# PE warm-up work at kernel start: order and extent of the PSUM touch matmuls, plus extra transposes in the first row turn

A Trainium2 kernel in Tile, reviewed for correctness before it was run.

## The reference

~~~python
import numpy as np
import jax
import jax.numpy as jnp
def _softmax(x, axis=-1):
    return jax.nn.softmax(x, axis=axis)
def _gelu(x):
    return jax.nn.gelu(x, approximate=True)
def _silu(x):
    return jax.nn.silu(x)
def _sigmoid(x):
    return jax.nn.sigmoid(x)
def _layernorm(x, axis=-1, eps=1e-05):
    m = jnp.mean(x, axis=axis, keepdims=True)
    v = jnp.var(x, axis=axis, keepdims=True)
    return (x - m) / jnp.sqrt(v + eps)
def _scatter_add(tgt, idx, src, axis=0):
    return tgt.at[idx].add(src)
def _segment_sum(src, seg, n):
    return jax.ops.segment_sum(src, seg, n)
kernel_name = 'mk_cond_resid_d1_seqx_r4_d36b50'
def setup_inputs(seed: int=0):
    np.random.seed(seed)
    _w = jnp.asarray
    def _rec_inputs():
        import jax
        import jax.numpy as jnp
        _rk = jax.random.key(seed)
        x = -0.0005207 + 1.001 * jax.random.normal(jax.random.fold_in(_rk, 1), (8, 512, 256), jnp.float32)
        _lenS = 512 - jax.random.randint(jax.random.fold_in(_rk, 7), (8,), 0, max(1, 512 // 4) + 1, jnp.int32)
        _lenS2 = 512 - jax.random.randint(jax.random.fold_in(_rk, 8), (8,), 0, max(1, 512 // 4) + 1, jnp.int32)
        fside_Bx8_0 = jax.random.uniform(jax.random.fold_in(_rk, 11), (8, 8), jnp.float32, 0.0, 0.556406)
        condB_sharedgateprob = jax.random.uniform(jax.random.fold_in(_rk, 12), (8,), jnp.float32, 0.0, 0.794948)
        return (x, fside_Bx8_0, condB_sharedgateprob)
    x, fside_Bx8_0, condB_sharedgateprob = _rec_inputs()
    def _L0_cond_setup():
        import jax, jax.numpy as jnp
        import numpy as np
        E, B, S, D, F = (8, 2, 256, 256, 1024)
        key = jax.random.key(seed)
        ks = jax.random.split(key, 9)
        sc_d = 1.0 / np.sqrt(D)
        sc_f = 1.0 / np.sqrt(F)
        hidden_states = jax.random.normal(ks[0], (B, S, D), dtype=jnp.float32)
        gating_probs = jax.nn.softmax(jax.random.normal(ks[1], (B, E), dtype=jnp.float32), axis=-1)
        shared_gate_prob = jax.nn.sigmoid(jax.random.normal(ks[2], (B, 1), dtype=jnp.float32))
        Wg = jax.random.normal(ks[3], (E, D, F), dtype=jnp.float32) * sc_d
        Wu = jax.random.normal(ks[4], (E, D, F), dtype=jnp.float32) * sc_d
        Wd = jax.random.normal(ks[5], (E, F, D), dtype=jnp.float32) * sc_f
        Sg = jax.random.normal(ks[6], (D, F), dtype=jnp.float32) * sc_d
        Su = jax.random.normal(ks[7], (D, F), dtype=jnp.float32) * sc_d
        Sd = jax.random.normal(ks[8], (F, D), dtype=jnp.float32) * sc_f
        return {'hidden_states': hidden_states, 'gating_probs': gating_probs, 'shared_gate_prob': shared_gate_prob, 'Wg': Wg, 'Wu': Wu, 'Wd': Wd, 'Sg': Sg, 'Su': Su, 'Sd': Sd}
    _L0_cond_all = _L0_cond_setup()
    _L0_cond_in = {k: v for k, v in _L0_cond_all.items() if k in ('Wg', 'Wu', 'Wd', 'Sg', 'Su', 'Sd')}
    del _L0_cond_all
    return {'x': x, 'fside_Bx8_0': fside_Bx8_0, 'condB_sharedgateprob': condB_sharedgateprob, 'L0_cond_Wg': _L0_cond_in['Wg'], 'L0_cond_Wu': _L0_cond_in['Wu'], 'L0_cond_Wd': _L0_cond_in['Wd'], 'L0_cond_Sg': _L0_cond_in['Sg'], 'L0_cond_Su': _L0_cond_in['Su'], 'L0_cond_Sd': _L0_cond_in['Sd']}
def reference(x, fside_Bx8_0, condB_sharedgateprob, L0_cond_Wg, L0_cond_Wu, L0_cond_Wd, L0_cond_Sg, L0_cond_Su, L0_cond_Sd):
    import jax
    import jax.numpy as jnp
    def _L0_cond_ref(hidden_states, gating_probs, shared_gate_prob, Wg, Wu, Wd, Sg, Su, Sd):
        import jax, jax.numpy as jnp
        import numpy as np
        E, B, S, D, F = (8, 2, 256, 256, 1024)
        h = hidden_states
        g = jnp.einsum('bsd,edf->ebsf', h, Wg)
        u = jnp.einsum('bsd,edf->ebsf', h, Wu)
        expert_outs = jnp.einsum('ebsf,efd->ebsd', jax.nn.silu(g) * u, Wd)
        expert_output = jnp.einsum('be,ebsd->bsd', gating_probs, expert_outs)
        shared = jnp.einsum('bsf,fd->bsd', jax.nn.silu(h @ Sg) * (h @ Su), Sd)
        sg = shared_gate_prob[:, :, None]
        return (1.0 - sg) * expert_output + sg * shared
    x = x + _L0_cond_ref(x, fside_Bx8_0, condB_sharedgateprob[:, None], L0_cond_Wg, L0_cond_Wu, L0_cond_Wd, L0_cond_Sg, L0_cond_Su, L0_cond_Sd)
    return x
~~~

## The kernel before

This version passed the check below.

Parts that the change does not touch are left out, as marked.

~~~python
import re
from contextlib import ExitStack
from functools import partial
import numpy as np
import concourse.bass as bass
import concourse.tile as tile
from concourse import mybir
from concourse.bass import ts
from concourse.masks import make_identity
from concourse._compat import with_exitstack
F32 = mybir.dt.float32
AF = mybir.ActivationFunctionType
ALU = mybir.AluOpType
PSUM = bass.MemoryType.PSUM
class Buf:
    def __init__(self, plan, pool, shape, dtype, name, tag=None, bufs=None, psum=False):
        self.plan, self.pool, self.args = plan, pool, (shape, dtype)
        self.kw = {"name": name, **({"tag": tag} if tag else {}), **({"bufs": bufs} if bufs else {})}
        self.psum, self.name = psum, name
        self.ring = None
        if tag is not None and bufs:
            self.ring = plan.rings.setdefault((id(pool), tag), Ring(bufs))
# ... lines 23 to 37 left out
    def real(self):
        if self.tile is None:
            self.tile = self.pool.tile(*self.args, **self.kw)
# ... lines 41 to 47 left out
class View:
# ... lines 49 to 66 left out
    def rearrange(self, *a, **kw):
# ... lines 68 to 83 left out
        return v
    def unsqueeze(self, *a):
        return self._later("unsqueeze", a, {})
    def to_broadcast(self, *a):
        return self._later("to_broadcast", a, {})
    def size(self):
        n = 1
# ... lines 91 to 144 left out
class Plan:
    AFTER = {"DVE": 35.0, "ACT": 35.0, "POOL": 80.0, "PE": 55.0, "SP": 30.0}
# ... lines 147 to 150 left out
    def add(self, engine, took, hold, call, writes, reads, lock=False, work=None):
        op = Op()
        op.n, op.engine, op.took, op.hold, op.call = len(self.ops), engine, took, hold, call
        op.before, op.after, op.tiles, op.bufs, op.lock, op.work = set(), [], [], set(), lock, work
        for v, write in [(v, True) for v in writes] + [(v, False) for v in reads]:
            buf = v.buf
            op.bufs.add(buf)
# ... lines 158 to 294 left out
class Engine:
    PSUM = {"DVE": (160.0, 1.03, 83.0), "ACT": (164.0, 0.836, 94.0)}
    SBUF = {"DVE": (141.0, 1.043, 83.0), "ACT": (191.0, 0.848, 94.0), "POOL": (186.0, 2.12, 44.0)}
# ... lines 298 to 353 left out
):
    nc = tc.nc
    plan = Plan()
    gp, ve, ac, pe, sp = (
        Engine(plan, name, real)
        for name, real in (
# ... lines 360 to 362 left out
    B, S, D = x.shape
    E, _, F = Wg.shape
    P = 128
    HF = S // 2
    NT = S // P
    NE = E + 1
    NI = 4
    NR = 5
    NH = B // NI
    CI = (0.0, 1.0, -1.0, 2.0)
    SPS = {"01": (1, 0), "02": (0, 2), "12": (1, 2), "03": (3, 0), "13": (3, 1), "23": (3, 2)}
# ... lines 374 to 381 left out
    def pool(name, bufs=1, **kw):
        made = ctx.enter_context(tc.tile_pool(name=name, bufs=bufs, **kw))
# ... lines 384 to 393 left out
    dram = pool("dram", 1, space=bass.MemoryType.DRAM)
    ps_g = pool("ps_g", 3, space=PSUM)
    ps_o = pool("ps_o", 1, space=PSUM)
    raw = const.tile([P, NR, 2, 2, 2, P], F32, name="raw")
    rawd = const.tile([P, NI, 2, 2, P], F32, name="rawd")
    Pt = const.tile([P, 2, 8, HF], F32, name="Pt")
    Dt = const.tile([P, 2, 8, HF], F32, name="Dt")
    NCH = 9
    WB, BB = 5, 5
    sums = const.tile([P, NCH, 4, HF], F32, name="sums")
    ident = const.tile([P, P], F32, name="ident")
    plan.add("POOL", 2000.0, 2000.0, lambda: make_identity(nc, ident.real()), [ident], [])
    coef = const.tile([P, NE, B], F32, name="coef")
    gt = Dt[:, 1, 6, : B * E].rearrange("p (b e) -> p b e", e=E)
    sgt = const.tile([P, B], F32, name="sgt")
# ... lines 409 to 414 left out
    def make_coef():
        rest = const.tile([P, B], F32, name="rest")
# ... lines 417 to 442 left out
    def make_at(u, r):
        tmp = fpool.tile([P, 2, 2, P], F32, tag="w", name=f"at{u.name}_{r}", bufs=WB)
# ... lines 445 to 448 left out
        A = raw[:, slot(u, r), :, 1, s0:]
# ... lines 450 to 453 left out
    def make_ad(u, i):
# ... lines 455 to 458 left out
        if c not in (1.0, -1.0):
            tmp = fpool.tile([P, 2, 2, P], F32, tag="w", name=f"ad{u.name}_{i}", bufs=WB)[:, 0]
# ... lines 461 to 463 left out
    def d_forms(u, key):
        i, j = SPS[key]
        d = CI[i] - CI[j]
        U = dpool.tile([P, 2, P], F32, tag="ud", name=f"ud{u.name}_{key}")
        W = dpool.tile([P, 2, 2, P], F32, tag="wd", name=f"wd{u.name}_{key}")
# ... lines 469 to 505 left out
    def u_form(b):
        b.U = fpool.tile([P, 2, 2, P], F32, tag="u", name=f"u{b.full}")[:, :, : b.n]
        gp.tensor_tensor(b.U, raws(b.rI, 1), raws(b.rJ, 1), ALU.subtract)
    def w_form(b):
        b.W = []
        for n, what in enumerate((b.rI, b.rJ)):
            a = raws(what, 0)
            W = fpool.tile([P, 2, 2, P], F32, tag="w", name=f"w{n}{b.full}", bufs=WB)[:, :, : b.n]
# ... lines 514 to 528 left out
    def b_tiles(b):
        return [fpool.tile([P, S], F32, tag="b", name=f"b{n}{b.full}", bufs=BB) for n in range(2)]
    Y_BANKS = ("po1",) * 6 + ("g0", "g1") * 5
    turned = [0]
    def x_forms(b, v, bb, xt):
        tag = Y_BANKS[turned[0]]
        bank = (ps_g if tag[0] == "g" else ps_o).tile([P, S], F32, tag=tag, name=f"y{b.full}")
# ... lines 536 to 553 left out
    def x_v(b):
        b.v = fpool.tile([P, S], F32, tag="v", name=f"v{b.full}", bufs=3)
# ... lines 556 to 558 left out
        else:
            b.b = b_tiles(b)
            x_forms(b, b.v, b.b, {r: xhub[0, r] for r in range(NI) if (0, r) in xhub})
            to = xs[at] = dram.tile([P, 3, b.n * HF], F32, tag=f"xs{at[0]}_{at[1]}", name=f"xs{at[0]}_{at[1]}")
# ... lines 563 to 571 left out
    def new_bank(m, name):
        return ps_g.tile([P, S], F32, tag=f"g{m}", name=name)
# ... lines 574 to 583 left out
    def products(b, bank, w, rhs, m):
        for n in range(2):
            one = (w[:, n, 0], half(rhs, 0)) if b.kind == "s" else (w[:, m, n], half(rhs, n))
            pe.matmul(half(bank, n), *one, start=False, stop=True, skip_group_check=True)
    def R1(b, m):
        products(b, b.bank1[1 if b.kind == "s" else m], b.U, b.v, m)
# ... lines 590 to 595 left out
    def silu(b, key, at):
        b.sg[key] = spool.tile([P, S], F32, tag="sg", name=f"sg{b.full}{key}")
# ... lines 598 to 606 left out
    def R2(b, m, n):
# ... lines 608 to 621 left out
        if (b.key, n) not in u.h_:
            u.h_[b.key, n] = hpool.tile([P, 4, HF], F32, tag="h", name=f"h{n}_{b.full}")
# ... lines 624 to 627 left out
        else:
            feature(b, n, two(bank), bank, b.ij[0])
            ac.copy(to, two(bank))
            if b.kind == "a":
                u.X[b.key] = xxpool.tile([P, 4, HF], F32, tag="xx", name=f"X{b.key}_{u.name}")
# ... lines 633 to 641 left out
    def x_hub(hub):
        at = hub.u.h, hub.r
        if hub.u.n > 1:
            xhub[at] = xpool.tile([P, 2, S], F32, tag="x", name=f"x{hub.full}")
            sp.dma_start(xhub[at], xd[at])
        hub.x = xhub[at]
    def P_step(hub, m):
        r = hub.r
        bank = hub.bank[m] = new_bank(m, f"cd_{hub.full}_{m}")
        for s in range(2):
            pe.matmul(
                half(bank, s), raw[:, slot(hub.u, r), m, 0, s], half(hub.x[:, 0], s),
                start=s == 0, stop=True, skip_group_check=True,
            )
        ac.copy(Pt[:, m, 2 * r : 2 * r + 2], two(bank))
    def Q_step(hub, m):
        u, r, bank = hub.u, hub.r, hub.bank[m]
        for s in range(2):
            pe.matmul(
                half(bank, s), raw[:, slot(u, r), m, 1, s], half(hub.x[:, 1], s),
                start=False, stop=True, skip_group_check=True,
            )
        if m == 0:
# ... lines 665 to 671 left out
    def tile_of(key):
        acc[key] = apool.tile([P, S], F32, tag=f"acc{key[0]}{key[1]}", name=f"acc{key[0]}{key[1]}_{key[2]}")
# ... lines 674 to 690 left out
    def v_tile(u, key):
        v = vpool.tile([P, S], F32, tag="V", name=f"V{key}_{u.name}")
# ... lines 693 to 704 left out
    def store_V(limit):
        while late and late[0][0] <= limit:
            _, key, u, v = late.pop(0)
            vd[key] = dram.tile([P, S], F32, tag=f"V{key}_{u.n % 2}", name=f"Vd{key}_{u.name}")
# ... lines 709 to 711 left out
    DELAY = {"01": 7, "02": 7, "12": 4, "03": 4, "13": 4, "23": 4}
    BY_DMA = (('02', 0), ('02', 1), ('12', 0), ('12', 1), ('13', 1))
    def make_sums(u, key):
        i, j = SPS[key]
        def both(n, l, t):
            gp.dma_start(
                pick(sums, n, l), t.unsqueeze(1).to_broadcast([P, 2, 4, HF]), accum_op=ALU.add
            )
        todo = []
        for n, (k, l) in enumerate(((i, j), (j, i))):
            t = u.h_[key, n]
            if (key, n) in BY_DMA:
                todo.append((n, (("p", k), ("q", l)), t))
            else:
                todo += [(l, (("q", l),), t), (k, (("p", k),), t)]
        todo.sort(key=lambda job: (job[0], job[1][0][0] == "p"))
        for _, whats, t in todo:
            for what, l in whats:
                if what == "q" and l not in u.cols:
                    u.cols[l] = free_sums.pop(0)
                    if len(whats) > 1:
                        ac.copy(sums[:, u.cols[l]], sums[:, u.rows[l]])
                    else:
                        what = "new"
                if what == "p":
                    at = to = u.rows[l]
                else:
                    to = u.cols[l]
                    at = u.rows[l] if what == "new" else to
            if len(whats) > 1:
                yield whats, partial(both, u.rows[whats[0][1]], u.cols[whats[1][1]], t)
            else:
                yield whats, partial(add, sums[:, to], sums[:, at], t)
    def group(t, g):
        return t[:, 2 * g : 2 * g + 2]
    tails, ending = [0], []
    def d_stage(u, what, key, k, tail):
        if what in "rts":
            i, j = SPS[key]
            d = CI[i] - CI[j]
            if what == "r":
                u.chain[key] = ps_o.tile([P, S], F32, tag=f"po{k}", name=f"ch{key}_{u.name}")
            bank = u.chain[key]
            w, t = {
                "r": (u.Wd[key][:, 0], u.h_[key, 0]),
                "t": (u.Ud[key], u.X.get(key)),
                "s": (u.Wd[key][:, 1], u.h_[key, 1]),
            }[what]
            for g in range(2):
                pe.matmul(
                    two(bank), w[:, g], group(t, g),
                    start=what == "r" and g == 0, stop=True, skip_group_check=True,
                )
                if g == 0:
                    yield
            if what == "r":
                put(("B", j, u.h), bank, 1.0)
                u.V[key] = v_tile(u, key)
            elif what == "t":
                put(("B", i, u.h), bank, -1.0)
            else:
                if tail:
                    ve.tensor_add(u.V[key], u.V[key], bank)
                else:
                    add_V(u, key, u.V[key], bank)
            if what == "s" and u.closes:
                for name, c in ((("b", i, u.h), 1.0 / d), (("b", j, u.h), -1.0 / d), (("B", i, u.h), 1.0)):
                    if tail:
                        ending.append((name, c, u.V[key]))
                    else:
                        put(name, bank, c)
                done.add((u.h, key))
        else:
            i = key
            flush(u, (what, i))
            name = ("b" if what == "p" else "B"), i, u.h
            last = tail and i >= 2
            full = name in acc and (last or what == "p" and not tail)
            if tail:
                bank = ps_g.tile([P, S], F32, tag=f"g{tails[0] % 2}", name=f"{what}{i}_{u.name}")
                tails[0] += 1
            else:
                bank = ps_o.tile([P, S], F32, tag=f"po{k}", name=f"{what}{i}_{u.name}")
            if full:
                ac.copy(bank, acc[name])
            at = u.rows[i] if what == "p" else u.cols[i]
            for g in range(2):
                pe.matmul(
                    two(bank), rawd[:, i, g, 0 if what == "p" else 1], group(sums[:, at], g),
                    start=not full and g == 0, stop=True, skip_group_check=True,
                )
                if g == 0:
                    yield
            if u.e == 3:
                residual(units[u.n + 1].hubs[i].x, i, what, bank)
            if last:
                c, t = [(c, t) for n, c, t in ending if n == name][-1] if (i, what) != (2, "q") else (0.0, None)
                if what == "q":
                    b = acc["b", i, u.h]
                    if t is None:
                        c, t = -CI[i], b
                    else:
                        ve.scalar_tensor_tensor(t, b, -CI[i], t, ALU.mult, ALU.add)
                ve.scalar_tensor_tensor(acc[name], t, c, bank, ALU.mult, ALU.add)
            elif full:
                ac.copy(acc[name], bank)
            else:
                put(name, bank, 1.0)
            free_sums.append(at)
            if u.closes:
                done.add((u.h, what, i))
        if tail and turning:
            turning.pop(0)()
        if u.closes:
            for n in range(NI):
                need = {(u.h, "p", n), (u.h, "q", n)} | {(u.h, k) for k, v in SPS.items() if n in v}
                if need <= done and (u.h, n) not in closed:
                    closed.add((u.h, n))
                    close_row(u.h, n)
        yield
    done, closed = set(), set()
    def residual(xt, r, what, bank):
        main = 1.0 if what == "p" else CI[r]
        if main == 1.0:
            ve.tensor_add(bank, bank, xt[:, 0])
        elif main != 0.0:
            ve.scalar_tensor_tensor(bank, xt[:, 0], main, bank, ALU.mult, ALU.add)
        cs = [cof(r, s) if what == "p" else 1.0 + CI[r] * cof(r, s) for s in range(2)]
        if cs == [1.0, 1.0]:
            ve.tensor_add(bank, bank, xt[:, 1])
            return
        for s, c in enumerate(cs):
            if c != 0.0:
                ve.scalar_tensor_tensor(half(bank, s), half(xt[:, 1], s), c, half(bank, s), ALU.mult, ALU.add)
    def close_row(h, i):
        b, Bt = acc.pop(("b", i, h)), acc.pop(("B", i, h))
        if h + 1 < NH:
            for _ in range(int(abs(CI[i]))):
                gp.tensor_tensor(Bt, Bt, b, ALU.subtract if CI[i] > 0 else ALU.add)
        elif i < 2 and CI[i] != 0.0:
            ve.scalar_tensor_tensor(Bt, b, -CI[i], Bt, ALU.mult, ALU.add)
        if h + 1 < NH:
            t = xpool.tile([P, S // 32, 2, 32], F32, tag="x", name=f"to{h}_{i}")
            for k, a in enumerate((b, Bt)):
                ve.transpose(t[:, :, k], a.rearrange("p (c d) -> p c d", d=32))
            to = out[NI * h + i].rearrange("s (k q d) -> q s k d", k=2, d=32)
            for q in range(4):
                sp.dma_start(to[q], t[ts(q, 32)], run=128)
        elif i >= 2:
            turning.append(partial(turn_out, h, i, b, Bt))
        else:
            t = xpool.tile([P, 2, S], F32, tag="x", name=f"to{h}_{i}")
            to = out[NI * h + i].rearrange("(c r t) d -> r t c d", r=32, t=NT)
            for k, a in enumerate((b, Bt)):
                ve.transpose(t[:, k], a)
                for q in range(4):
                    sp.dma_start(
                        to[:, :, :, ts(4 * k + q, 32)],
                        t[ts(q, 32), k].rearrange("r (t c d) -> r t c d", t=NT, d=32),
                        run=128,
                    )
    turning = []
    def turn_out(h, i, b, Bt):
        t = xpool.tile([P, NT, 2, P], F32, tag="x", name=f"to{h}_{i}")
        for k, a in enumerate((b, Bt)):
            bank = ps_g.tile([P, S], F32, tag=f"g{k}", name=f"to{h}_{i}_{k}")
            at = bank.rearrange("s (t d) -> s t d", t=NT)
            for n in range(NT):
                pe.transpose(at[:, n], a[:, ts(n, P)], ident)
            if k == 0:
                ac.copy(t[:, :, k], at)
            else:
                ve.tensor_copy(t[:, :2, k], at[:, :2])
                ac.copy(t[:, 2:, k], at[:, 2:])
        sp.dma_start(out[NI * h + i].rearrange("(p t) (k d) -> p t k d", t=NT, k=2), t)
    loaded = {}
    def load_rows(b):
        t = loaded[b] = const_rows(b)
        for c in range(2):
            sp.dma_start(
                t[:, 2 * c : 2 * c + 2], x[b].rearrange("(p t) d -> p t d", t=NT)[:, 2 * c : 2 * c + 2, :]
            )
    def const_rows(b):
        return sums[:, 4 + b]
    def turn_rows(r):
        xt = xhub[0, r] = xpool.tile([P, 2, S], F32, tag="x", name=f"x0_{r}")
        for k in (1, 0):
            pt = ps_o.tile([P, S], F32, tag=f"po{k}", name=f"pt{r}_{k}")
            at = pt.rearrange("d (l t h) -> d t h l", l=4, h=32)
            for t in range(NT):
                pe.transpose(at[:, t], loaded[r][:, t, ts(k, P)], ident)
            if k == 1:
                ac.copy(xt[:, 1], pt)
                continue
            for s in range(2):
                c = cof(r, s)
                if c == 0.0:
                    ve.tensor_copy(half(xt[:, 0], s), half(pt, s))
                else:
                    ve.scalar_tensor_tensor(
                        half(xt[:, 0], s), half(xt[:, 1], s), -c, half(pt, s), ALU.mult, ALU.add
                    )
        xd[0, r] = dram.tile([P, 2, S], F32, tag=f"xd0_{r}", name=f"xd0_{r}")
        sp.dma_start(xd[0, r], xt)
    BATCHES = [k + c for k in SPS for c in "ab"] + [f"{r}s" for r in range(NI)]
    def prepare(h):
        for r in range(NI):
            to = xd[h, r] = dram.tile([P, 2, S], F32, tag=f"xd{h}_{r}", name=f"xd{h}_{r}")
            rows = xpool.tile([P, 2, S], F32, tag="x", name=f"xin{h}_{r}")
            at = x[NI * h + r].rearrange("(c r t) d -> r t c d", r=32, t=NT)
            for k in (1, 0):
                for q in range(4):
                    sp.dma_start(
                        rows[ts(q, 32), k].rearrange("r (t c d) -> r t c d", t=NT, d=32),
                        at[:, :, :, ts(4 * k + q, 32)],
                        run=128,
                    )
            yield
            yield
            both = xpool.tile([P, 2, S], F32, tag="x", name=f"xt{h}_{r}")
            ve.transpose(both[:, 1], rows[:, 1])
            yield
            ve.transpose(both[:, 0], rows[:, 0])
            for s in range(2):
                c = cof(r, s)
                if c != 0.0:
                    y, z = half(both[:, 0], s), half(rows[:, 1], s)
                    ac.mul(z, half(both[:, 1], s), -c)
                    gp.tensor_tensor(y, y, z, ALU.add)
            yield
            sp.dma_start(to, both)
            yield
        for name in BATCHES:
            b = Batch(units[NE * h], name)
            to = dram.tile([P, 3, b.n * HF], F32, tag=f"xs{h}_{name}", name=f"xs{h}_{name}")
            at = {}
            for n in sorted({p[0] for q in b.pairs for p in q}):
                at[n] = xpool.tile([P, 2, S], F32, tag="x", name=f"xf{h}_{name}_{n}")
                sp.dma_start(at[n], xd[h, n])
            yield
            yield
            for n in range(b.n):
                (i, si), (j, sj) = b.pairs[n]
                v = half(at[j][:, 0], sj)
                b0, b1 = half(at[j][:, 1], sj), half(at[i][:, 1], si)
                gp.tensor_tensor(v, half(at[i][:, 0], si), v, ALU.subtract)
                ac.mul(v, v, 1.0 / b.d[n])
                gp.tensor_tensor(b0, b0, v, ALU.add)
                gp.tensor_tensor(b1, b1, v, ALU.add)
                for k, t in enumerate((v, b0, b1)):
                    sp.dma_start(half(to[:, k], n), t)
                yield
            xs[h, name] = to
            yield
    def touch_banks():
        zero = const.tile([P, P], mybir.dt.bfloat16, name="zero")
        ve.memset(zero, 0.0)
        warm = const.tile([P, 1], F32, name="warm")
        ac.activation(warm, ident[:, 0:1], AF.Silu)
        for pl, tag, n in ((ps_g, "g0", 3), (ps_g, "g1", 3), (ps_o, "po0", 1), (ps_o, "po1", 1)):
            for k in range(n):
                bank = pl.tile([P, S], F32, tag=tag, name=f"touch{tag}{k}")
                pe.matmul(
                    bank.rearrange("p (n f) -> p n f", f=P), zero,
                    zero.unsqueeze(1).to_broadcast([P, S // P, P]), start=True, stop=True,
                )
    SEQ = "01a 01b h2 02a 2s 02b 12a h3 12b 3s 03a 03b 13a h0' 13b 0s' 23a h1' 23b 1s'".split()
    items = []
    def item(u, what):
        if what[0] == "h":
            hub = Hub(u, int(what[1]))
            u.hubs[hub.r] = hub
            items.append(hub)
        else:
            items.append(Batch(u, what))
    for u in units:
        u.hubs = {}
    for what in ("h0", "0s", "h1", "1s"):
        item(units[0], what)
    for u in units:
        u.first = len(items)
        for what in SEQ:
            if what[-1] == "'":
                if u.n + 1 < len(units):
                    item(units[u.n + 1], what[:-1])
            else:
                item(u, what)
    EVEN = "r23' t23' s23' r01 t01 s01 r02 t02 s02 r03 t03 s03 q0".split()
    ODD = "p1' q1' p2' q2' p3' q3' r12 t12 s12 p0 r13 t13 s13".split()
    PERIOD = 100.0
    stages = []
    for u in units + [None]:
        n = len(units) if u is None else u.n
        for k in range(26):
            what = (EVEN, ODD)[k % 2][k // 2]
            v = n - 1 if what[-1] == "'" else n
            if 0 <= v < len(units) and (u is not None or what[-1] == "'"):
                stages.append((n, k, units[v], what[0], what[1:].rstrip("'")))
    base = {}
    G = [0]
    queue = []
    for n, k, u, what, key in stages:
        queue.append((n, k, u, what, key if what in "rts" else int(key)))
    running = []
    def place(n, k, half_):
        return base[n] + PERIOD / 26 * k + PERIOD / 52 * half_
    LEAD = 2
    def d_events(n, k, u, what, key):
        if what == "r":
            i, j = SPS[key]
            if key == "01":
                load = (0, 1)
            else:
                load = {"02": (2,), "03": (3,)}.get(key, ())
            for i in load:
                make_ad(u, i)
            d_forms(u, key)
    dpos = [0]
    lpos = [0]
    def run_d(limit):
        while True:
            if not running:
                if not queue or queue[0][0] not in base or place(queue[0][0], queue[0][1], 0) > limit:
                    return
                n, k, u, what, key = queue.pop(0)
                running.append((d_stage(u, what, key, k % 2, n == len(units)), n, k))
                next(running[0][0])
                continue
            gen, n, k = running[0]
            if place(n, k, 1) > limit:
                return
            next(gen)
            running.pop()
    AHEAD = {"01": 4}
    def ahead_d(limit):
        while lpos[0] < len(stages):
            n, k, u, what, key = stages[lpos[0]]
            if n not in base or place(n, k, 0) - AHEAD.get(key, 8) > limit:
                return
            d_events(n, k, u, what, key)
            lpos[0] += 1
    loads = []
    for u in units:
        for i, k in ((0, 0), (1, 4), (2, 8), (3, 12)):
            loads.append((u.n, k, u, i))
    cpos = [0]
    def load_ahead(limit):
        while cpos[0] < len(loads):
            n, k, u, i = loads[cpos[0]]
            if n not in base or place(n, k, 0) > limit:
                return
            load_d(u, i)
            cpos[0] += 1
    prep = [None, 0]
    next_job = [0]
    TURN_AT = {0: 1, 4: 2, 5: 3}
    def tick():
        G[0] += 1
        g = G[0]
        load_ahead(g)
        store_V(g)
        ahead_d(g)
        run_d(g)
        if jobs and g >= max(next_job[0], jobs[0][2]):
            jobs.pop(0)[-1]()
            next_job[0] = g + 1.5
        if prep[0] is not None and g >= prep[1]:
            next(prep[0], None)
            prep[1] = g + 7
    def begin(k):
        it = items[k]
        for u in units:
            if u.first == k:
                base[u.n] = G[0]
                if u.n == 1:
                    prep[0] = prepare(1)
        if k in TURN_AT:
            turn_rows(TURN_AT[k])
        if k + 1 < len(items) and items[k + 1].kind == "h":
            make_at(items[k + 1].u, items[k + 1].r)
        if k + 2 < len(items):
            nxt = items[k + 2]
            if nxt.kind == "h":
                x_hub(nxt)
            else:
                u_form(nxt)
                w_form(nxt)
                x_v(nxt)
        if k + 1 < len(items):
            nxt = items[k + 1]
            if nxt.kind != "h":
                x_b(nxt)
                for key, n, r in (("03b", 1, 1), ("13b", 1, 2), ("23b", 1, 3), ("23b", 2, 0)):
                    if nxt.name == key and nxt.u.n + n < len(units):
                        load_raw(units[nxt.u.n + n], r)
    def pre(k, m):
        if k >= len(items):
            return
        it = items[k]
        if it.kind == "h":
            P_step(it, m)
        elif it.kind != "s" or m == 1:
            R1(it, m)
        else:
            return
        tick()
    def seeded(b, m):
        if b is not None and b.kind != "h":
            seed(b, m)
    def opened(b, m):
        if b is not None and b.kind != "h":
            open_other(b, m)
    load_raw(units[0], 0)
    load_gates()
    touch_banks()
    for r in range(NI):
        load_rows(r)
        if r:
            load_raw(units[0], r)
    load_raw(units[1], 0)
    make_coef()
    turn_rows(0)
    make_at(units[0], 0)
    x_hub(items[0])
    u_form(items[1])
    w_form(items[1])
    x_v(items[1])
    for m in range(2):
        P_step(items[0], m)
    for k, it in enumerate(items):
        begin(k)
        nxt, then = (items[k + n] if k + n < len(items) else None for n in (1, 2))
        if it.kind == "h":
            for m in range(2):
                Q_step(it, m)
                tick()
                if k == 0 and m == 0:
                    seeded(nxt, 1)
                pre(k + 1, m)
                opened(nxt, m)
                seeded(then, m)
        else:
            one = it.kind == "s"
            for m in range(2):
                pre(k + 1, m)
                if nxt is not None and nxt.kind == "s":
                    opened(nxt, m)
                if one:
                    opened(nxt, m)
                    R2(it, 1, m)
                    seeded(then, m)
                    tick()
                    continue
                R2(it, m, 0)
                seeded(then, m)
                tick()
                R2(it, m, 1)
                if nxt is not None and nxt.kind != "s":
                    opened(nxt, m)
                tick()
    base[len(units)] = G[0]
    end = G[0]
    while queue or running:
        tick()
    for job in turning:
        job()
    T = mybir.EngineType
# ... lines 1179 to 1181 left out
_INS = [
# ... lines 1183 to 1192 left out
_OUTS = [((8, 512, 256), "float32")]
def kernel(**inputs):
# ... lines 1195 to 1201 left out
    for name in _INS:
        a = _np.ascontiguousarray(inputs[name])
        arrays[f"in_{name}_dram"] = a
        args.append(nc.dram_tensor(f"in_{name}_dram", a.shape, _mybir.dt.from_np(a.dtype), kind="ExternalInput").ap())
    for i, (shape, dtype) in enumerate(_OUTS):
        dt = _mybir.dt.from_np(_np.dtype(dtype))
        args.append(nc.dram_tensor(f"out_{i}_dram", shape, dt, kind="ExternalOutput").ap())
# ... lines 1209 to 1214 left out
~~~

## The change

The change keeps the TensorEngine busy through the start of the kernel, so that its clock is already raised when the first real matmuls arrive. `touch_banks` now touches the `ps_o` banks first and the `ps_g` banks last, then issues four more zero matmuls of decreasing width on the last touched bank. `turn_rows(0)` adds two transposes into a `g1` tile named `busy`, which nobody reads, to fill the wait before the first hub products.

~~~diff
--- before.py
+++ after.py
@@ -910,8 +910,12 @@
                 else:
                     ve.scalar_tensor_tensor(
                         half(xt[:, 0], s), half(xt[:, 1], s), -c, half(pt, s), ALU.mult, ALU.add
                     )
+        if r == 0:
+            bank = ps_g.tile([P, S], F32, tag="g1", name="busy")
+            for n in range(2):
+                pe.transpose(bank[:, ts(n, P)], loaded[r][:, NT - 1, ts(n, P)], ident)
         xd[0, r] = dram.tile([P, 2, S], F32, tag=f"xd0_{r}", name=f"xd0_{r}")
         sp.dma_start(xd[0, r], xt)
     BATCHES = [k + c for k in SPS for c in "ab"] + [f"{r}s" for r in range(NI)]
     def prepare(h):
@@ -967,15 +971,20 @@
         zero = const.tile([P, P], mybir.dt.bfloat16, name="zero")
         ve.memset(zero, 0.0)
         warm = const.tile([P, 1], F32, name="warm")
         ac.activation(warm, ident[:, 0:1], AF.Silu)
-        for pl, tag, n in ((ps_g, "g0", 3), (ps_g, "g1", 3), (ps_o, "po0", 1), (ps_o, "po1", 1)):
+        for pl, tag, n in ((ps_o, "po0", 1), (ps_o, "po1", 1), (ps_g, "g0", 3), (ps_g, "g1", 3)):
             for k in range(n):
                 bank = pl.tile([P, S], F32, tag=tag, name=f"touch{tag}{k}")
                 pe.matmul(
                     bank.rearrange("p (n f) -> p n f", f=P), zero,
                     zero.unsqueeze(1).to_broadcast([P, S // P, P]), start=True, stop=True,
                 )
+        for n in (4, 4, 1, 1):
+            pe.matmul(
+                bank.rearrange("p (n f) -> p n f", f=P)[:, :n], zero,
+                zero.unsqueeze(1).to_broadcast([P, n, P]), start=True, stop=True,
+            )
     SEQ = "01a 01b h2 02a 2s 02b 12a h3 12b 3s 03a 03b 13a h0' 13b 0s' 23a h1' 23b 1s'".split()
     items = []
     def item(u, what):
         if what[0] == "h":
~~~

## The check

The check is the build for the chip, then a run in the instruction-level simulator with its race detector on. The run must end, and the outputs must be finite and agree with the reference within bounds. The ways it can end:

A. it passes
B. a data race: two accesses to the same memory (SBUF, PSUM or DRAM) that nothing orders, a PSUM bank conflict among them
C. a semaphore race: a wait that different increments can meet, or an increment or clear that is not ordered with a wait and can change what the wait sees
D. deadlock or hang: instructions wait on each other for ever, whether the build finds the cycle, the simulator stops, or the run times out
E. NaN or inf turns up in an output or on the way
F. wrong values: finite, but they differ from the reference by more than the check allows
G. a read of memory that was never written or still holds another tile's data, or an access out of bounds
H. the build refuses the kernel: no space, an operand or instruction that the hardware rules do not allow, or a check of the builder such as low-precision accumulation
I. the chip stops the program with an error

## The review, before the run

**PSUM written-bits (highest risk).** The kernel accumulates onto banks that it first fills from another engine. `products` issues every matmul with `start=False, stop=True, skip_group_check=True`; `R1` passes it `b.bank1`, and `seed` prepares that bank. The body of `seed` is not shown. Since `Pt` lives in SBUF and `products` never starts a group, it is almost certainly an ACT or DVE write.

The Trainium skill's PSUM page says that such writes leave the written-bits alone. A matmul without the start flag then adds where the bit is set and overwrites where it is clear. This explains `touch_banks`: one full-width `start=True` matmul per physical bank sets all 512 columns.

The same page says that a starting matmul clears the bits of the whole 2 KiB bank and sets only the columns it writes. `P_step` already depends on this: `start=s == 0` on half 0 must clear half 1 too, or half 1 would add to old data. The version before passed, so the simulator follows the rule.

**The four extra matmuls.** After the reordered loop, `bank` is `touchg12`, the third `g1` slot. `for n in (4, 4, 1, 1)` writes `[:, :n]` with `start=True`. The last one clears 512 columns and sets columns 0–127. Columns 128–511 of that slot are left with clear bits. All four write the same bank, so they cannot be reordered.

**The `busy` tile.** It holds two fp32 transposes into columns 0–127 and 128–255. If each starts its own group, only 128–255 stay set; 256–511 are clear in any case.

**Who gets those slots.** `g1` has three slots. Taken in rotation, before the change:
- `touchg10`, `touchg11`, `touchg12` take slots 0, 1, 2.
- `cd` of hub 0, m=1, takes slot 0.
- The bank of `0s`, from `if k == 0 and m == 0: seeded(nxt, 1)`, takes slot 1, with all bits set.

After the change:
- `busy` takes slot 0.
- `cd` of hub 0, m=1, takes slot 1. Its two halves cover the bank, so it is sound.
- The bank of `0s` takes slot 2, where only columns 0–127 are set.

`R1(b, 1)` then runs `products` on that bank with `start=False`. Columns 128–511 take the product alone and lose the seed from `Pt`. That spoils half of the first half-bank and all of the second. The values are finite, pass through `silu` and the down projection, and reach the output rows of unit 0.

The early `y` tiles are on `po1` (the first six of `Y_BANKS`), so they do not shift the `g1` rotation.

If Tile reuses the newest free slot, `cd` could restore the damaged bank first. If it takes the lowest free one, slot 2 is met later by either a `cd` or a seeded bank. No line guarantees a full-width start before a seed.

**Checked and found safe**
- PSUM space: 3 + 3 + 1 + 1 = 8 banks, and no new tag.
- `ps_o` bits: `turn_rows` already left partial bits on `po0` and `po1`. For unit 0 the first stages on them are `r01` and `r12`, which start over the whole bank.
- `g0`: three full touches, nothing added.
- Reads: `loaded[0][:, NT - 1, ts(n, P)]` is row tile 3 of 4, columns 0–255 of 256, loaded before `turn_rows(0)`. The zero operand is set by `ve.memset`.
- Shapes: `[P, n, P]` matches the sliced bank for n = 4 and 1; at most 512 fp32 columns per matmul.
- Races and semaphores: all new writes are PE writes to tracked tiles, and Tile generates the waits. `busy` has no reader and is released like a touch tile.
- Deadlock: `busy` needs one `g1` slot while only finished touch tiles hold them.
- NaN: a clear bit causes an overwrite with finite data.

**Least trusted place:** the final `n = 1` matmul on `touchg12`, together with the one-slot shift from `busy`, because the next full-width start no longer precedes a seed on that bank.

Chances: A 0.23, B 0.02, C 0.01, D 0.02, E 0.01, F 0.67, G 0.02, H 0.02, I 0.00.

Forecast: F.

## The result

The version gave wrong values.

~~~text
output 0 (8, 512, 256): relative error 2.462e-02 (under 2e-2 is asked for); farthest at (0, 125, 155): -0.5790601372718811 for -1.0914803743362427
~~~

## Why

**The fault.** The change leaves at least one PSUM bank of tag `g1` with part of its written-bits clear, and seeded work on such a bank needs the bits set.

The Trainium skill's PSUM page gives the rule. A starting matmul clears the bits of the whole 2 KiB bank and sets only the columns it writes. ACT and DVE writes change no bits. A matmul without the start flag adds where the bit is set and overwrites where it is clear.

The kernel fills a bank from another engine and then accumulates onto it. The pattern is printed in `d_stage`: `ac.copy(bank, acc[name])`, then matmuls with `start=not full and g == 0`. `products` has the matching half: `start=False, stop=True, skip_group_check=True` on `b.bank1`, after `seed`. The body of `seed` is left out, so its engine is inferred. The touch matmuls set every column's bit once so that this works.

**Order of events.** With the reordered loop, `bank` ends as `touchg12`. The loop `for n in (4, 4, 1, 1)` then writes `[:, :n]` with `start=True`. The last pass sets columns 0–127 and leaves 128–511 clear. In `turn_rows(0)`, `busy` writes only columns 0–255 of a `g1` slot. If a transpose carries the start flag, at least 256–511 are clear there too.

Assume the three slots are taken in turn, and that `seed`, whose body is left out, opens a `g1` bank for m=1. `busy` takes slot 0, the `cd` bank of hub 0 with m=1 takes slot 1, and the `0s` bank from `seeded(nxt, 1)` takes slot 2, which is `touchg12`. Before the change, `0s` had slot 1 with all bits set. Now `R1` overwrites the seed in columns 128–511 with the bare product. The result is finite and wrong.

**Fit with the message.** Hub `r` holds input row `r` of the first half, so a fault in `0s` should show in output row 0, as it does.
- Token 125 is p=31, t=1 in `load_rows`. The rearrangement in `turn_rows` sends it to l=3, h=7, which is column 3·128 + 32 + 7 = 423.
- `close_row` agrees: 125 = 7·16 + 13, and 13·32 + 7 = 423.
- Column 423 is position 167 of the second half of 256. For kind `s`, `products` puts `w[:, n, 0]` in bank half `n`. Bits 128–511 clear means that position 167 loses its seed in both bank halves.

One element is only a fit, not proof.

**Repair.** None is shown. One that the rules support is to run the extra matmuls as `(1, 1, 4, 4)`, so the last start covers all 512 columns, and to drop the `busy` tile (not run). That gives every `g1` slot full bits and the `g1` order back to the version that passed. It cures the cause rather than quieting the check. Doing only one of the two may leave a partly clear slot for a later seeded bank.

The reordering of the touch loop matters here because it makes `bank` a `g1` tile. The touches themselves are still full width.

**Not settled.** The evidence does not show which slot Tile really handed to each bank, or whether the `busy` slot also reached a seeded bank. It does not show how much of the 2.462e-02 comes from each addition.

## On a chip

A trn2 chip would do harm in the same way: by the Trainium skill's PSUM page the start clears the bank's bits, engine writes do not set them, and the next matmul without the start flag overwrites the seed where the bit is clear, with wrong numbers and no error. This rests on that page and the printed flags; no chip run is shown.

## The review in hindsight

The review chose the right letter and named the cause. The deciding step was "The last one clears 512 columns and sets columns 0–127", joined to the count of three `g1` slots that brings `0s` to slot 2. The location in the tool's message, row 0 and token 125, which works out to column 423, fits that bank.

There is one real gap. The review noted that `busy` leaves "256–511 … clear in any case", which needs a transpose that carries the start flag, and then treated the tile mainly as a one-slot shift. It did not follow slot 0 to its next user, which may also be a seeded bank, so the share of that tile in the error stays open.

The seed's engine was inferred as "almost certainly an ACT or DVE write". Stronger printed support was available in `d_stage`, where `ac.copy(bank, acc[name])` is followed by `start=not full and g == 0`.

## What to carry to other kernels

Dummy matmuls and transposes are not free of effect: each start clears the written-bits of its whole bank, in the quadrants it writes, and sets at most the columns it writes. Where a kernel seeds PSUM from ACT or DVE and accumulates without a start, check that, from the last start on each physical slot up to the seed, matmuls have written every column that the seed fills, in every quadrant it uses. When a tile is added to a tag, count the slot rotation again, because later tiles may then inherit another slot's bits.
